# A change to a kernel

A Trainium2 kernel in raw Bass. Each change is traced through the code before it is run; then its result is given, and at the end why.

## The inputs

From the reference program:

~~~python
kernel_name = 'mk_flamingo_gated_d2_seqx_r4_9e6c19'
~~~

The reference program's inputs, by name, type and shape:

~~~text
x: float32 [4, 512, 256]
ctx_2048: float32 [4, 512, 512]
g_xattn: float32 [2]
g_ffn: float32 [2]
L0_xattn_w_qkv: float32 [768, 256]
L0_xattn_w_proj: float32 [256, 256]
L0_xattn_b_proj: float32 [256]
L0_ffn_Win: float32 [256, 64]
L0_ffn_bin_: float32 [64]
L0_ffn_W1: float32 [64, 16]
L0_ffn_b1: float32 [64, 16]
L0_ffn_W2: float32 [64, 16]
L0_ffn_b2: float32 [64]
L0_ffn_Wout: float32 [64, 256]
L0_ffn_bout: float32 [256]
L1_xattn_Wq: float32 [256, 1024]
L1_xattn_Wkv: float32 [512, 2048]
L1_xattn_null_kv: float32 [2, 64]
L1_xattn_Wout: float32 [1024, 256]
L1_xattn_ln_scale: float32 [256]
L1_xattn_ln_bias: float32 [256]
L1_ffn_Wg: float32 [256, 8]
L1_ffn_bg: float32 [8]
L1_ffn_W1: float32 [8, 256, 1024]
L1_ffn_W2: float32 [8, 1024, 256]
L1_ffn_W3: float32 [8, 256, 1024]
~~~

## The kernel

This version passes the check below. Parts that the changes do not touch are left out, as marked.

~~~python
from contextlib import ExitStack
import concourse.bass as bass
from concourse import mybir
F32 = mybir.dt.float32
F32R = mybir.dt.float32r
U32 = mybir.dt.uint32
ALU = mybir.AluOpType
ACT = mybir.ActivationFunctionType
AX_X = mybir.AxisListType.X
P = 128
BANK = 512
LN_EPS = 1e-5
# ... lines 13 to 15 left out
class Shapes:
    def __init__(self, x, ctx, w_win, w_router, moe_w1, null_kv, wq1):
        self.B, self.N, self.D = x.shape
        self.M, self.C = ctx.shape[1], ctx.shape[2]
        self.TT = self.N // P
        self.T = self.B * self.TT
# ... lines 22 to 33 left out
class Norm:
# ... lines 35 to 37 left out
    def statistics(self, dve, rows, eps):
        for _ in self.statistics_steps(dve, rows, eps):
            pass
    def statistics_steps(self, dve, rows, eps):
        nc, n = self.nc, self.tiles
        dve.drain()
        for t in range(n):
            nc.vector.bn_stats(self.stats[:, t, :], rows(t))
        yield
        dve.drain()
        for t in range(n):
            nc.vector.bn_aggr(self.mv[:, t, :], self.stats[:, t, :])
        dve.drain()
        var, guess, half, tmp = (self.work[:, i, 0:n] for i in range(4))
        nc.vector.tensor_scalar(var, self.mv[:, 0:n, 1], 1.0, eps, ALU.mult, ALU.add)
        dve.drain()
        nc.vector.tensor_scalar(tmp.bitcast(U32), var.bitcast(U32), 1, None, ALU.logical_shift_right)
        nc.vector.tensor_scalar(half, var, -0.5, None, ALU.mult)
        dve.drain()
        nc.vector.tensor_scalar(guess.bitcast(U32), tmp.bitcast(U32), -1.0, float(RSQRT_MAGIC), ALU.mult, ALU.add)
        yield
        dve.drain()
        for _ in range(self.STEPS):
            nc.vector.tensor_tensor(tmp, guess, guess, ALU.mult)
            dve.drain()
            nc.vector.tensor_tensor(tmp, tmp, half, ALU.mult)
            dve.drain()
            nc.vector.scalar_tensor_tensor(out=guess, in0=tmp, scalar=1.5, in1=guess, op0=ALU.add, op1=ALU.mult)
            dve.drain()
        self.rstd = guess
        yield
    def apply(self, out, row, t):
        return self.nc.vector.tensor_scalar(out, row, self.mv[:, t, 0:1], self.work[:, 1, t:t + 1],
                                            ALU.subtract, ALU.mult)
def norm_rows(dve, norm, x, out, b, tiles, with_statistics=True):
    if with_statistics:
        norm.statistics(dve, lambda t: x[:, b * tiles + t, :], LN_EPS)
    for t in range(tiles):
        last = norm.apply(out[:, b * tiles + t, :], x[:, b * tiles + t, :], t)
    return last
def layer0(nc, s, g, bank, wide, dram):
    T, H, DH, N, D, B = s.TT, s.H, s.DH0, s.N, s.D, s.B
    ST = 64
    M_ROW = 2 * DH
    LAST = slice(M_ROW + 1, M_ROW + 1 + DH)
    HQ = 4
    QUADS = H // HQ
    NQ = B * QUADS
    SLOTS = 3
    KT = s.KT0
    NCTX = KT - T
    SCALE = float(DH) ** -0.5
    PT_RING = 6
    MAXES = HQ * T * 2
# ... lines 92 to 123 stand in the diff
    slots.update({(TAIL, 1, c): ("oT", B - 1, c) for c in range(2)})
    slots.update({(TAIL, 2, h): ("out", B - 1, h) for h in range(2)})
    slots.update({(TAIL, 3, c): ("xT2", B - 1, c) for c in range(2)})
    slots[TAIL, 4, 0] = ("sin", B - 1)
    slots.update({(TAIL, 5, h): ("ffn", B - 1, h) for h in range(2)})
    def read_by_dve(fill):
        return fill[0] in ("tok", "out", "ffn")
# ... lines 131 to 137 stand in the diff
            fill_bank[slots[at]] = START_BANKS[n % len(START_BANKS)]
        elif at[0] == TAIL:
            fill_bank[slots[at]] = TAIL_BANKS[n % len(TAIL_BANKS)]
        else:
            fill_bank[slots[at]] = MISC
        fill_before[slots[at]] = user.get(fill_bank[slots[at]])
        user[fill_bank[slots[at]]] = slots[at]
    first_users = {}
    for at in sorted(slots):
        if at[0] < 0:
            first_users[fill_bank[slots[at]]] = slots[at]
    with ExitStack() as ctx:
        def sb(name, shape, dt=F32):
            return ctx.enter_context(nc.sbuf_tensor("l0_" + name, shape, dt))
        def sem(name):
            return ctx.enter_context(nc.semaphore("l0_" + name))
        w_qkv = sb("w_qkv", [P, s.DC, 3 * D])
        w_proj = sb("w_proj", [P, s.DC, D])
        b_proj = sb("b_proj", [P, D])
        w_in = sb("w_in", [P, s.DC, P])
        w_out = sb("w_out", [P, D])
        b_out = sb("b_out", [P, D])
        b_in = sb("b_in", [P, 1])
        w1 = sb("w1", [P, 8])
        b1 = sb("b1", [P, 8])
        w2 = sb("w2", [P, 8])
        b2 = sb("b2", [P, 1])
        gates_raw = sb("gates_raw", [P, 4])
        raw = sb("raw", [P, T + KT, D])
        v_raw = sb("v_raw", [P, KT, D])
        xn = sb("xn", [P, T, D])
        xT = sb("xT", [P, s.DC, N])
        ffn_xn = sb("ffn_xn", [P, T, D])
        ffn_xT = sb("ffn_xT", [P, s.DC, N])
        q_stack = sb("q_stack", [P, T, HQ, ST])
        k_stack = sb("k_stack", [P, KT, HQ, ST])
        kT = sb("kT", [P, SLOTS, 2, KT * P], F32R)
        qT = sb("qT", [P, SLOTS, HQ, N], F32R)
        v_ones = sb("v_ones", [P, SLOTS, KT, HQ, 2 * DH])
        max_cols = sb("max_cols", [P, T, P])
        tile_max = sb("tile_max", [P, 2, T, HQ, 2])
# ... lines 179 to 187 left out
        norm = Norm(nc, T, sb("stats", [P, T, 6]), sb("mv", [P, T, 2]), sb("work", [P, 4, T]))
        norm_ffn = Norm(nc, T, sb("ffn_stats", [P, T, 6]), sb("ffn_mv", [P, T, 2]), sb("ffn_work", [P, 4, T]))
        q_raw, k_raw = raw[:, 0:T, :], raw[:, T:T + KT, :]
        gates_loaded = sem("gates_loaded")
        gates_ready = sem("gates_ready")
        biases_loaded = sem("biases_loaded")
        biases_ready = sem("biases_ready")
        qkv_loaded = sem("qkv_loaded")
        loaded = sem("weights_loaded")
        x_loaded = [sem(f"x_loaded_{b}") for b in range(B)]
        ctx_k_loaded = sem("ctx_k_loaded")
        ctx_v_loaded = sem("ctx_v_loaded")
        filled = sem("constants_filled")
        xn_ready = sem("xn_ready")
        k_rounded = sem("k_rounded")
        k_dup = sem("k_dup")
        q_rounded = sem("q_rounded")
        q_dup = sem("q_dup")
        v_ready = sem("v_ready")
        misc_psum = sem("misc_psum")
        misc_act = sem("misc_read_act")
        misc_dve = sem("misc_read_dve")
        max_psum = sem("max_psum")
        max_read = sem("max_read")
        negmax = sem("negmax")
        rows_dve = sem("rows_dve")
        s_psum = sem("s_psum")
        exp_done = sem("exp_done")
        pv_done = sem("pv_done")
        pv_copied = sem("pv_copied")
        bias_added = sem("bias_added")
        xn2_ready = sem("xn2_ready")
        unit_ready = sem("unit_ready")
        unit_used = sem("unit_used")
        def tokens(b):
            return g["x"][:, b * T:(b + 1) * T, :]
        def heads_of(src, quad):
            return src[:, :, quad * HQ * DH:(quad + 1) * HQ * DH].rearrange("p t (h d) -> p t h d", h=HQ)
        def maxes(q, kt):
            first = MAXES * q + 4 * kt + MAX_AHEAD
            return [m for m in range(first, first + 4) if 0 <= m < MAXES * NQ]
# ... lines 229 to 234 stand in the diff
        with nc.Block() as block:
            @block.sync
            def _(sp):
                def load_tokens(b):
                    sp.dma_start(tokens(b), dram["x"][b].rearrange("(t p) n -> p t n", p=P)).then_inc(x_loaded[b], 16)
                def load_keys(b):
                    sp.dma_start(k_raw[:, 0:NCTX, :], dram["ctx"][b][:, 0:D].rearrange("(t p) n -> p t n", p=P)
                                 ).then_inc(ctx_k_loaded, 16)
                def load_values(b):
                    sp.dma_start(v_raw[:, 0:NCTX, :], dram["ctx"][b][:, D:2 * D].rearrange("(t p) n -> p t n", p=P)
                                 ).then_inc(ctx_v_loaded, 16)
                load_tokens(0)
                sp.dma_start(w_qkv[:], dram["w_qkvT"].rearrange("(c p) n -> p c n", p=P)).then_inc(qkv_loaded, 16)
                load_keys(0)
                load_values(0)
                sp.dma_start(b_proj[:], dram["b_proj"].partition_broadcast(P)).then_inc(biases_loaded, 16)
                sp.dma_start(b_out[:], dram["b_out"].partition_broadcast(P)).then_inc(biases_loaded, 16)
                for b in range(1, B):
                    load_tokens(b)
                sp.dma_start(w_proj[:], dram["w_projT"].rearrange("(c p) n -> p c n", p=P)).then_inc(loaded, 16)
                for half in range(2):
                    sp.dma_start(w_in[:, :, half * s.FM:(half + 1) * s.FM],
                                 dram["w_in"].rearrange("(c p) n -> p c n", p=P)).then_inc(loaded, 16)
                    rows = slice(half * s.FM, (half + 1) * s.FM)
                    sp.dma_start(w_out[rows, :], dram["w_out"]).then_inc(loaded, 16)
                    sp.dma_start(b_in[rows, :], dram["b_in"].unsqueeze(1)).then_inc(loaded, 16)
                    for dst, src in ((w1, "w1"), (b1, "b1"), (w2, "w2")):
                        sp.dma_start(dst[rows, :], dram[src][:, 8 * half:8 * half + 8]).then_inc(loaded, 16)
                sp.wait_ge(filled, 1)
                sp.dma_start(b2[0:s.FM, :], dram["b2"].unsqueeze(1)).then_inc(loaded, 16)
                for b in range(1, B):
                    sp.wait_ge(k_dup, b * QUADS)
                    load_keys(b)
                    sp.wait_ge(v_ready, b * QUADS)
                    load_values(b)
            @block.tensor
            def _(pe):
                def wait_read(fill):
                    pe.wait_ge(misc_dve if read_by_dve(fill) else misc_act, read_no[fill])
                    if fill[0] == "max":
                        pe.wait_ge(rows_dve, fill[1] + 1)
                def max_scores(m):
                    q, h, t, half = max_of(m)
                    if m % MAXES == 0:
# ... lines 279 to 296 stand in the diff
                    for i in range(2):
                        last = nc.tensor.matmul(bank(2 * (n % 2) + i), kT[:, q % SLOTS, c, kt * P:(kt + 1) * P],
                                                qT[:, q % SLOTS, 2 * c + i, :], start=True, stop=True)
                    last.then_inc(s_psum, 1)
                def weigh_values(q, kt):
                    n = 2 * (q * KT + kt)
                    pe.wait_ge(exp_done, n + 2)
                    if kt == 0:
                        pe.wait_ge(v_ready, q + 1)
                        if q >= 1:
                            pe.wait_ge(pv_copied, q)
                        else:
                            wait_read(first_users[O_BANK])
                    for j in range(HQ):
                        last = nc.tensor.matmul(bank(O_BANK)[32 * j:32 * j + 32, :], v_ones[:, q % SLOTS, kt, j, :],
                                                probs[:, (n + j // 2) % PT_RING, j % 2, :],
                                                start=(kt == 0), stop=(kt == KT - 1), tile_position=(0, 32 * j),
                                                skip_group_check=True)
                    last.then_inc(pv_done, 1)
                def transposes(out, sources):
                    for i, src in enumerate(sources):
                        last = nc.tensor.transpose(out[:, i * P:(i + 1) * P], src, g["ident"][:])
                    return last
                def fill(at):
                    if at not in slots:
                        return
                    what = slots[at]
                    kind, (x, y) = what[0], (what[1:] + (0,))[0:2]
                    out = bank(fill_bank[what])
                    if fill_before[what] is not None:
                        wait_read(fill_before[what])
                    if kind == "k":
                        if y == 0:
                            pe.wait_ge(filled, 1)
                            pe.wait_ge(k_dup, x + 1)
                        last = transposes(out, [k_stack[:, 2 * y + k, 2 * c:2 * c + 2, :].rearrange("p h r -> p (h r)")
                                                for c in range(2) for k in range(2)])
                    elif kind == "q":
                        if y == 0:
                            pe.wait_ge(q_dup, x + 1)
# ... lines 337 to 344 left out
                    elif kind == "xT":
# ... lines 346 to 348 left out
                    elif kind == "qk":
                        if y == 0:
                            pe.wait_ge(misc_act, read_no["xT", x, s.DC - 1])
                            if x == 0:
                                pe.wait_ge(qkv_loaded, 16)
                        for c in range(s.DC):
                            last = nc.tensor.matmul(out, xT[:, c, y * P:(y + 1) * P], w_qkv[:, c, 0:2 * D],
                                                    start=(c == 0), stop=(c == s.DC - 1))
                    elif kind == "v":
                        for t in range(2):
                            for c in range(s.DC):
                                last = nc.tensor.matmul(out[:, t * D:(t + 1) * D], xT[:, c, (2 * y + t) * P:(2 * y + t + 1) * P],
# ... lines 361 to 374 left out
                    elif kind == "xT2":
                        pe.wait_ge(xn2_ready, (x + 1) * T)
                        last = transposes(out, [ffn_xn[:, t, y * P:(y + 1) * P] for t in range(T)])
                    elif kind == "sin":
                        pe.wait_ge(misc_act, read_no["xT2", x, s.DC - 1])
# ... lines 380 to 404 left out
                weigh_values(NQ - 1, KT - 1)
                pe.wait_ge(exp_done, 2 * NQ * KT)
                pe.wait_ge(max_read, MAXES * NQ)
# ... lines 408 to 411 left out
            def _(act):
# ... lines 413 to 418 left out
                def keep_sums(q):
# ... lines 420 to 422 left out
                    nc.scalar.activation(pv[:], bank(O_BANK), ACT.Copy).then_inc(pv_copied, 1)
                def read_fill(at):
# ... lines 425 to 430 left out
                    if kind == "k":
                        if x >= SLOTS and y == 0:
                            act.wait_ge(s_psum, 2 * KT * (x - SLOTS + 1))
                        last = nc.scalar.activation(kT[:, x % SLOTS, :, 2 * y * P:2 * (y + 1) * P],
                                                    src.rearrange("p (c n) -> p c n", c=2), ACT.Copy)
                    elif kind == "q":
                        if x == 0 and y == 0:
                            act.wait_ge(filled, 1)
                        for i in range(2):
                            rows = slice(i * ST, (i + 1) * ST)
                            last = nc.scalar.activation(qT[rows, x % SLOTS, 2 * y + i, :], src[rows, :], ACT.Copy)
                    elif kind == "max":
                        for h in range(2):
                            row = row_of(h)
                            last = nc.scalar.activation(qT[row:row + 1, x % SLOTS, h, :], src[32 * h:32 * h + 1, :], ACT.Copy)
                    elif kind == "xT":
                        last = nc.scalar.activation(xT[:, y, :], src, ACT.Copy)
                    elif kind == "qk":
# ... lines 449 to 460 left out
                    elif kind == "xT2":
# ... lines 462 to 467 left out
                def unit(b, i):
                    k = 8 * b + i
                    if i == 0:
                        act.wait_ge(misc_act, read_no["sin", b])
# ... lines 472 to 475 left out
                for i in range(2):
                    for j, name in enumerate(("g_xattn", "g_ffn")):
# ... lines 478 to 481 left out
                for q, kt in steps:
# ... lines 483 to 490 left out
                    for i, at in enumerate(UNIT_AT):
                        if b >= 1 and at == (r, kt):
                            unit(b - 1, i)
                keep_sums(NQ - 1)
                for at in sorted(slots):
                    if at[0] == TAIL:
                        read_fill(at)
                        if slots[at][0] == "sin":
                            for i in range(8):
                                unit(B - 1, i)
            @block.gpsimd
            def _(pool):
                def add_bias(b, bias, n):
# ... lines 504 to 506 left out
                        pool.wait_ge(misc_dve, read_no["out", b, 1])
                    for t in range(T):
                        nc.gpsimd.tensor_tensor(x_bias[:, t, :], tokens(b)[:, t, :], bias[:], ALU.add).then_inc(bias_added, 1)
                nc.gpsimd.memset(g["ident"][:], 0.0)
                nc.gpsimd.memset(b2[:], 0.0)
                pool.drain()
                nc.gpsimd.affine_select(out=g["ident"][:], in_=g["ident"][:], compare_op=ALU.not_equal, fill=1.0,
                                        base=0, pattern=[[-1, P]], channel_multiplier=1)
                nc.gpsimd.memset(max_cols[:], 0.0)
                nc.gpsimd.memset(qT[:].bitcast(F32), 0.0).then_inc(filled, 1)
                nc.gpsimd.memset(v_ones[:], 1.0)
                pool.drain()
                for q in range(NQ + 1):
                    b, r = divmod(q - 2, QUADS)
                    if q < NQ:
                        quad = q % QUADS
                        pool.wait_ge(q_rounded, q + 1)
                        nc.gpsimd.tensor_copy(q_stack[:, :, :, DH:2 * DH], q_stack[:, :, :, 0:DH])
                        nc.gpsimd.tensor_tensor(q_stack[:, :, :, LAST], heads_of(q_raw, quad), q_stack[:, :, :, 0:DH],
                                                ALU.subtract).then_inc(q_dup, 1)
                        pool.wait_ge(k_rounded, q + 1)
                        nc.gpsimd.tensor_copy(k_stack[:, :, :, LAST], k_stack[:, :, :, 0:DH])
                        nc.gpsimd.tensor_tensor(k_stack[:, :, :, DH:2 * DH], heads_of(k_raw, quad), k_stack[:, :, :, 0:DH],
                                                ALU.subtract).then_inc(k_dup, 1)
                        if quad == 0:
                            pool.wait_ge(ctx_v_loaded, 16 * (q // QUADS + 1))
                            pool.wait_ge(misc_act, read_no["v", q // QUADS, 1])
                        if q >= SLOTS:
                            pool.wait_ge(pv_done, KT * (q - SLOTS + 1))
                        nc.gpsimd.tensor_copy(v_ones[:, q % SLOTS, :, :, 0:DH], heads_of(v_raw, quad)).then_inc(v_ready, 1)
                    if q == 0:
                        pool.wait_ge(biases_ready, 1)
                    if b >= 1 and r == 0:
                        add_bias(b - 1, b_proj, 0)
                    if b >= 1 and r == 1:
                        add_bias(b - 1, b_out, 1)
                add_bias(B - 1, b_proj, 0)
                add_bias(B - 1, b_out, 1)
            @block.vector
            def _(dve):
# ... lines 547 to 553 stand in the diff
                    dve.drain()
                    nc.vector.tensor_reduce(out=max_cols[:, :, 0:P:32].bitcast(F32R), in_=tile_max[:, q % 2],
                                            axis=AX_X, op=ALU.max, negate=True).then_inc(negmax, 1)
                def place_rows(q):
                    fill = ("max", q)
                    dve.wait_ge(misc_psum, fill_no[fill] + 1)
                    for h in range(2, HQ):
                        row = row_of(h)
                        last = nc.vector.tensor_copy(qT[row:row + 1, q % SLOTS, h, :],
                                                     bank(fill_bank[fill])[32 * h:32 * h + 1, :])
                    last.then_inc(rows_dve, 1)
                def round_keys(q):
                    b, quad = divmod(q, QUADS)
                    if quad == 0:
                        dve.wait_ge(ctx_k_loaded, 16 * (b + 1))
                        dve.wait_ge(misc_act, read_no["qk", b, T - 1])
                    if q >= 1:
                        dve.wait_ge(misc_psum, fill_no["k", q - 1, 3] + 1)
                    nc.vector.tensor_copy(k_stack[:, :, :, 0:DH].bitcast(F32R), heads_of(k_raw, quad)).then_inc(k_rounded, 1)
                def round_queries(q):
                    b, quad = divmod(q, QUADS)
                    if quad == 0:
                        dve.wait_ge(misc_act, read_no["qk", b, T - 1])
                    if q >= 1:
                        dve.wait_ge(misc_psum, fill_no["q", q - 1, 1] + 1)
                    nc.vector.tensor_copy(q_stack[:, :, :, 0:DH].bitcast(F32R), heads_of(q_raw, quad)).then_inc(q_rounded, 1)
                def normalize(q):
                    b, quad = divmod(q, QUADS)
                    fill = ("tok", q)
                    if b >= 1 and quad == 0:
                        dve.wait_ge(misc_psum, fill_no["oT", b - 1, s.DC - 1] + 1)
                    dve.wait_ge(misc_psum, fill_no[fill] + 1)
                    o = bank(fill_bank[fill]).rearrange("p (t j d) -> p t j d", t=T, j=HQ)
                    nc.vector.reciprocal(recip[:], o[:, :, :, DH])
                    dve.drain()
                    for t in range(T):
                        last = nc.vector.tensor_tensor(o_tok[:, t, HQ * quad:HQ * (quad + 1), :], o[:, t, :, 0:DH],
                                                       recip[:, t, :].unsqueeze(2).to_broadcast([P, HQ, DH]), ALU.mult)
                    last.then_inc(misc_dve, 1)
                def add_result(kind, b, h, gate, n):
                    fill = (kind, b, h)
                    dve.wait_ge(misc_psum, fill_no[fill] + 1)
                    dve.wait_ge(bias_added, (2 * b + n) * T + 2 * h + 2)
                    for t in range(2):
                        x_t = tokens(b)[:, 2 * h + t, :]
                        last = nc.vector.scalar_tensor_tensor(out=x_t, in0=bank(fill_bank[fill])[:, t * D:(t + 1) * D],
                                                              scalar=gate, in1=x_bias[:, 2 * h + t, :], op0=ALU.mult,
                                                              op1=ALU.add)
                    last.then_inc(misc_dve, 1)
                def add_attention(b, h):
                    add_result("out", b, h, g["gates"][:, 0:1], 0)
                def add_ffn(b, h):
                    add_result("ffn", b, h, g["gates"][:, 1:2], 1)
                def norm_tokens(b):
                    for t in range(T):
                        norm.apply(xn[:, t, :], tokens(b)[:, t, :], t).then_inc(xn_ready, 1)
                def norm_rows2(b):
                    for t in range(T):
                        norm_ffn.apply(ffn_xn[:, t, :], tokens(b)[:, t, :], t).then_inc(xn2_ready, 1)
                def weigh_unit(b, i):
                    k = 8 * b + i
                    dve.wait_ge(unit_ready, k + 1)
                    if i == 0:
                        if b >= 1:
                            dve.wait_ge(misc_psum, fill_no["ffn", b - 1, 1] + 1)
                        else:
                            dve.wait_ge(loaded, 16 * 14)
                        nc.vector.tensor_scalar(gated[:], units[:, 0, :], w2[:, 0:1], b2[:, 0:1], ALU.mult,
                                                ALU.add).then_inc(unit_used, 1)
                    else:
                        dve.drain()
                        nc.vector.scalar_tensor_tensor(out=gated[:], in0=units[:, i % 2, :], scalar=w2[:, i:i + 1],
                                                       in1=gated[:], op0=ALU.mult, op1=ALU.add).then_inc(unit_used, 1)
                chain = {}
                def piece(q, kt):
                    b, r = divmod(q, QUADS)
                    if kt == 2 and q >= 1:
# ... lines 631 to 648 stand in the diff
                            chain["ffn"] = norm_ffn.statistics_steps(dve, lambda t: tokens(b - 1)[:, t, :], LN_EPS)
                        if kt in (0, 1, 3):
                            next(chain["ffn"])
                        if kt == 4:
                            norm_rows2(b - 1)
                    for i, at in enumerate(UNIT_AT):
                        if b >= 1 and at == (r, kt):
# ... lines 656 to 663 stand in the diff
                for _ in norm.statistics_steps(dve, lambda t: tokens(0)[:, t, :], LN_EPS):
                    pass
                norm_tokens(0)
                nc.vector.memset(k_stack[:], 0.0)
                nc.vector.memset(q_stack[:], 0.0)
                dve.drain()
                nc.vector.memset(k_stack[:, :, :, M_ROW:M_ROW + 1], 1.0)
                dve.wait_ge(gates_ready, 1)
                dve.wait_ge(biases_loaded, 32)
                nc.vector.tensor_scalar(b_proj[:], b_proj[:], g["gates"][:, 0:1], None, ALU.mult)
                nc.vector.tensor_scalar(b_out[:], b_out[:], g["gates"][:, 1:2], None, ALU.mult).then_inc(biases_ready, 1)
                for q, kt in steps:
                    ahead = maxes(q, kt)
                    for m in ahead[0:3]:
                        take_max(m)
                    piece(q, kt)
                    for m in ahead[3:4]:
                        take_max(m)
                    late_piece(q, kt)
                normalize(NQ - 1)
                for h in range(2):
                    add_attention(B - 1, h)
                for _ in norm_ffn.statistics_steps(dve, lambda t: tokens(B - 1)[:, t, :], LN_EPS):
                    pass
                norm_rows2(B - 1)
                for i in range(8):
                    weigh_unit(B - 1, i)
                for h in range(2):
                    add_ffn(B - 1, h)
def layer1(nc, s, g, bank, wide, dram):
    T, H, DH, N, D = s.TT, s.H, s.DH1, s.N, s.D
    PAIRS = H // 2
    KT = s.KT1
    SCALE = float(DH) ** -0.5
    GROUPS = s.B * PAIRS
    LAST = PAIRS - 1
    MISC, O_BANK = 7, 6
    O_RING = PAIRS + 2
    ident, x_resid, gates, routed = g["ident"], g["x"], g["gates"], g["routed"][:, :, 0:s.D]
    slots = {}
    for i in range(-3, GROUPS):
# ... lines 705 to 719 left out
        if b + 1 < s.B and p == 5:
            late = {c: ("xT", b + 1, c) for c in range(s.DC)}
        if b + 1 < s.B and p == 6:
            late = {0: ("null", b + 1), 1: ("v", b + 1, 0, 0)}
        if b + 1 < s.B and p == 7:
            late = {y: ("v", b + 1, 0, 1 + y) for y in range(2)}
        if b + 1 == s.B and p == 7:
            late[0] = ("null_probs", b)
        slots.update({(i, 3, y): fill for y, fill in late.items()})
    def read_by_dve(fill):
        return fill[0] in ("k", "null") or fill[0] == "xT" and fill[2] == 1
    fills = [slots[at] for at in sorted(slots)]
    fill_no = {fill: n for n, fill in enumerate(fills)}
    read_no = {fill: sum(read_by_dve(f) == read_by_dve(fill) for f in fills[:n + 1]) for n, fill in enumerate(fills)}
    with ExitStack() as ctx:
        def sb(name, shape, dt=F32):
            return ctx.enter_context(nc.sbuf_tensor("l1_" + name, shape, dt))
        def sem(name):
            return ctx.enter_context(nc.semaphore(name))
# ... lines 739 to 750 left out
        xT = sb("xT", [P, s.DC, N])
# ... lines 752 to 769 left out
        norm = Norm(nc, T, stats, mv, work)
# ... lines 771 to 800 left out
        def tokens(b):
            return x_resid[:, b * T:(b + 1) * T, :]
# ... lines 803 to 807 left out
        with nc.Block() as block:
            @block.sync
            def _(sp):
# ... lines 811 to 817 left out
                for b in range(1, s.B):
# ... lines 819 to 821 left out
            def _(pe):
# ... lines 823 to 834 left out
                def project_queries(i):
# ... lines 836 to 838 left out
                    for c in range(s.DC):
                        last = nc.tensor.matmul(bank(MISC), wq[:, c, p * P:(p + 1) * P], xT[:, c, :],
                                                start=(c == 0), stop=(c == s.DC - 1))
                    return last
                def project_keys(i, chunks):
# ... lines 844 to 848 left out
                    for c in chunks:
                        last = nc.tensor.matmul(bank(MISC), wk[:, c, p * P:(p + 1) * P], ctxT[:, c, :],
                                                start=(c == 0), stop=(c == s.CC - 1))
                    return last
                def values(b, half, kt):
                    if b == 0 and half == 0 and kt == 0:
                        pe.wait_ge(wv_loaded, 16)
                    for c in range(s.CC):
                        last = nc.tensor.matmul(bank(MISC), ctxT[:, c, kt * P:(kt + 1) * P],
                                                wv[:, c, half * BANK:(half + 1) * BANK],
                                                start=(c == 0), stop=(c == s.CC - 1))
                    return last
                def transpose_tokens(b, c):
                    pe.wait_ge(xn_ready, (b + 1) * T)
                    for t in range(T):
                        last = nc.tensor.transpose(bank(MISC)[:, t * P:(t + 1) * P], rows[:, t, c * P:(c + 1) * P], ident[:])
                    return last
                def null_scores(b):
                    if b == 0:
                        pe.wait_ge(w_null_ready, 1)
                    for t in range(T):
                        for c in range(s.DC):
                            last = nc.tensor.matmul(bank(MISC)[:, t * H:(t + 1) * H], xT[:, c, t * P:(t + 1) * P],
                                                    w_null[:, c, :], start=(c == 0), stop=(c == s.DC - 1))
                    return last
                def null_values():
                    pe.wait_ge(wo_loaded, 16)
                    pe.wait_ge(null_v_ready, 1)
                    for p in range(PAIRS):
                        last = nc.tensor.matmul(bank(MISC)[:, 0:D], null_v_cols[:, p * P:(p + 1) * P], wo[:, p, :],
                                                start=(p == 0), stop=(p == PAIRS - 1))
                    return last
                def transpose_null(b):
                    pe.wait_ge(null_cols_ready, b + 1)
                    for t in range(T):
                        last = nc.tensor.transpose(bank(MISC)[:, t * P:(t + 1) * P], null_cols[:, t, :], ident[:])
# ... lines 885 to 889 left out
                def fill(at):
# ... lines 891 to 905 left out
                    elif kind == "xT":
# ... lines 907 to 913 left out
                    else:
                        if rest[1] == 0:
                            pe.wait_ge(o_read, (rest[0] + 1) * PAIRS)
                        last = project_output(bank(MISC)[:, 0:D], *rest)
# ... lines 918 to 929 left out
                def weigh_values(i, kt):
# ... lines 931 to 937 left out
                    for j in range(2):
                        h = 2 * p + j
                        last = nc.tensor.matmul(bank(O_BANK)[j * DH:(j + 1) * DH, :], v_sb[:, kt, h * DH:(h + 1) * DH],
# ... lines 941 to 960 left out
                pe.wait_ge(misc_act, read_no["null_probs", s.B - 1])
                for t in range(T):
                    project_output(bank(t)[:, 0:D], s.B - 1, t).then_inc(out_psum, 1)
            @block.scalar
            def _(act):
# ... lines 966 to 982 left out
                def read_fill(at):
# ... lines 984 to 988 left out
                    if kind == "q":
# ... lines 990 to 992 left out
                        last = nc.scalar.activation(q_sb[:, i % 2, :], bank(MISC), ACT.Copy)
                    elif kind == "v":
                        b, half, kt = rest
                        if b >= 1:
                            act.wait_ge(pv_done, KT * PAIRS * b - (KT * PAIRS // 2 if half == 0 else 0))
                        last = nc.scalar.activation(v_sb[:, kt, half * BANK:(half + 1) * BANK], bank(MISC), ACT.Copy)
                    elif kind == "xT":
                        last = nc.scalar.activation(xT[:, rest[1], :], bank(MISC), ACT.Copy)
                    elif kind == "w_null_v":
                        last = nc.scalar.activation(w_null_v[:], bank(MISC)[:, 0:D], ACT.Copy)
                    elif kind == "null_probs":
                        last = nc.scalar.activation(null_pT[:], bank(MISC), ACT.Copy)
                    else:
                        last = nc.scalar.activation(rows[:, rest[1], :], bank(MISC)[:, 0:D], ACT.Copy)
# ... lines 1007 to 1014 left out
                def keep_result(i):
# ... lines 1016 to 1019 left out
                    nc.scalar.activation(oT[:, i % O_RING, :], bank(O_BANK), ACT.Copy).then_inc(o_read, 1)
# ... lines 1021 to 1032 left out
            def _(pool):
                nc.gpsimd.memset(null_cols[:], 0.0).then_inc(filled, 1)
                def add_bias(b):
                    x_b = tokens(b)
# ... lines 1037 to 1045 left out
                for b in range(s.B):
# ... lines 1047 to 1049 left out
                scale_output(s.B - 1)
            @block.vector
            def _(dve):
                def maxima(i, t):
                    n = i * T + t
                    dve.wait_ge(s_psum, n + 1)
                    nc.vector.reduce_max(row_max[:, t, :], wide(2 * (t % 2)).rearrange("p (j m) -> p j m", j=2), AX_X)
# ... lines 1057 to 1070 left out
                def read_fill(at):
# ... lines 1072 to 1076 left out
                    if kind == "k":
# ... lines 1078 to 1080 left out
                        last = nc.vector.tensor_copy(k_sb[:, i % 2, :], bank(MISC))
                    elif kind == "xT":
                        last = nc.vector.tensor_copy(xT[:, rest[1], :], bank(MISC))
                    else:
                        b = rest[0]
                        last = nc.vector.tensor_scalar(s_null[:, b % 2], bank(MISC)[:, 0:T * H].rearrange(
                            "p (t h) -> p t h", t=T), -SCALE, None, ALU.mult)
                    last.then_inc(misc_dve, 1)
                def token_statistics(b):
                    return norm.statistics_steps(dve, lambda t: tokens(b)[:, t, :], LN_EPS)
                def output_statistics(source):
                    return norm_out.statistics_steps(dve, source, LN_OUT_EPS)
                def norm_tokens(b, some):
                    for t in some:
                        norm.apply(rows[:, t, :], tokens(b)[:, t, :], t).then_inc(xn_ready, 1)
                def route_tokens(b, some):
                    for t in some:
                        norm.apply(routed[:, b * T + t, :], tokens(b)[:, t, :], t)
# ... lines 1099 to 1101 left out
                def add_output(b, some):
                    for t in some:
                        dve.wait_ge(bias_added, b * T + t + 1)
                        dve.wait_ge(scaled, b * T + t + 1)
                        nc.vector.tensor_tensor(tokens(b)[:, t, :], tokens(b)[:, t, :], rows[:, t, :], ALU.add)
# ... lines 1107 to 1117 left out
                def prepare_w_null():
                    dve.wait_ge(wq_loaded, 16)
                    dve.wait_ge(small_loaded, 16 * 5)
                    for c in range(s.DC):
# ... lines 1122 to 1124 left out
                        last = nc.vector.reduce_sum(w_null[:, c, :], w_null_tmp, AX_X)
                        dve.drain()
                    last.then_inc(w_null_ready, 1)
                def prepare_null_v():
                    dve.wait_ge(misc_psum, last_fill("xT", 0, 1))
# ... lines 1130 to 1137 left out
                def extra(b, p, r):
# ... lines 1139 to 1147 left out
                    if b + 1 < s.B:
                        if at == (1, 0):
                            steps["tokens"] = token_statistics(b + 1)
                        if p == 1 and r < 3:
                            next(steps["tokens"])
# ... lines 1153 to 1193 left out
                add_output(s.B - 1, range(T))
def experts(nc, s, g, bank, dram, out):
    T, D, E, N, B = s.T, s.D, s.E, s.N, s.B
    TB = s.TT
# ... lines 1198 to 1213 left out
    with ExitStack() as ctx:
        def sb(name, shape, dt=F32):
            return ctx.enter_context(nc.sbuf_tensor("moe_" + name, shape, dt))
        def sem(name):
            return ctx.enter_context(nc.semaphore(name))
# ... lines 1219 to 1225 left out
        before = sb("before", [P, E, E])
# ... lines 1227 to 1252 left out
        norm = Norm(nc, TB, stats, mv, work)
# ... lines 1254 to 1268 left out
        with ExitStack() as inner:
            xT = inner.enter_context(nc.sbuf_tensor("moe_xT", [P, s.DC, T * P], F32))
            cmp = inner.enter_context(nc.sbuf_tensor("moe_cmp", [P, T, E, E], F32))
            tie = inner.enter_context(nc.sbuf_tensor("moe_tie", [P, T, E, E], F32))
            with nc.Block() as block:
# ... lines 1274 to 1302 left out
                def _(dve):
                    for b in range(NB):
                        if b == NB - 1:
                            norm_rows(dve, norm, g["x"], xn[:, :, 0:D], b, TB).then_inc(xn_ready, 1)
                        dve.wait_ge(xT_psum, 2 * b + 2)
                        nc.vector.tensor_copy(xT[:, 1, b * N:(b + 1) * N], bank(2 * (b % 2) + 1)).then_inc(xT_dve, 1)
# ... lines 1309 to 1313 left out
                def _(act):
                    for b in range(NB):
                        act.wait_ge(xT_psum, 2 * b + 1)
                        nc.scalar.activation(xT[:, 0, b * N:(b + 1) * N], bank(2 * (b % 2)), ACT.Copy).then_inc(xT_act, 1)
                @block.tensor
                def _(pe):
                    def logits_of(blocks):
# ... lines 1321 to 1323 left out
                        for t in range(blocks[0] * TB, (blocks[-1] + 1) * TB):
                            for c in range(s.DC):
                                last = nc.tensor.matmul(bank(4)[:, t * E:(t + 1) * E], xT[:, c, t * P:(t + 1) * P],
# ... lines 1327 to 1341 left out
            with nc.Block() as block:
                @block.vector
                def _(dve):
# ... lines 1345 to 1357 left out
                    nc.vector.reduce_sum(rank[:], cmp[:], AX_X)
# ... lines 1359 to 1364 left out
                    nc.vector.reduce_max(top[:, 0, :], logits[:], AX_X)
                    dve.drain()
                    nc.vector.reduce_sum(top[:, 1, :], work8[:], AX_X)
# ... lines 1368 to 1393 left out
                    nc.vector.reduce_sum(n_tiles[:, 0, 1:E + 1], full[:], AX_X)
# ... lines 1395 to 1406 left out
                    nc.vector.reduce_sum(tile_expert[:], past[:], AX_X)
# ... lines 1408 to 1414 left out
                    for k in range(TOP):
                        nc.vector.reduce_sum(slot[:, k, :], chosen[:, k], AX_X)
# ... lines 1417 to 1470 left out
        with nc.Block() as block:
# ... lines 1472 to 1501 left out
            def _(pe):
# ... lines 1503 to 1511 left out
                def up(k):
# ... lines 1513 to 1516 left out
                    for n in range(2):
                        for c in range(s.DC):
                            hi, lo = w13_hi[:, k % SPLITS, n * s.DC + c, :], w13_lo[:, k % SPLITS, n * s.DC + c, :]
                            for j, (w, x_part) in enumerate(((hi, xs_hi), (hi, xs_lo), (lo, xs_hi))):
# ... lines 1521 to 1523 left out
                def down(k):
# ... lines 1525 to 1530 left out
                    for h in range(HALVES):
                        rows_h = slice(h * P, (h + 1) * P)
                        for j, (h_part, w) in enumerate(((hid_hi, hi), (hid_hi, lo), (hid_lo, hi))):
# ... lines 1534 to 1685 left out
def flamingo(nc, dram, out):
    s = Shapes(dram["x"], dram["ctx"], dram["w_in"], dram["w_router"], dram["moe_w1"], dram["null_kv"], dram["wq"])
    with ExitStack() as ctx:
        def sb(name, shape, dt=F32):
            return ctx.enter_context(nc.sbuf_tensor(name, shape, dt))
        psum = ctx.enter_context(nc.psum_tensor("psum", [P, 8 * BANK], F32))
        def bank(i):
            return psum[:, i * BANK:(i + 1) * BANK]
# ... lines 1694 to 1724 left out
~~~

## The check

Each version is built for the chip and then run in the instruction-level simulator with its race detector on. The run must end, and the outputs must be finite and agree with the reference within bounds. A version can fail by a data race, a semaphore race, a deadlock, NaN or inf, wrong values, a read of memory that it has not written, or a refusal by the build. The simulator fills memory that was never written with NaN and refuses most reads of bytes that still belong to an earlier tile.

## Change 1, to the kernel above

~~~diff
--- before.py
+++ after.py
@@ -92,32 +92,34 @@
     MAX_AHEAD = MAXES + 12
     MISC, O_BANK = 7, 6
     TAIL = NQ + 1
-    UNIT_AT = ((2, 1), (2, 3), (2, 4), (2, 4), (2, 5), (2, 6), (2, 7), (3, 0))
+    UNIT_AT = ((2, 3), (2, 4), (2, 4), (2, 5), (2, 6), (2, 7), (3, 0), (3, 0))
     slots = {}
     for q in range(-QUADS, NQ):
         b, r = divmod(q, QUADS)
         if 0 <= q + 2 < NQ:
-            slots[q, 0, 0] = ("q", q + 2, 0)
-            for k, at in enumerate(((1, 0), (2, 1), (3, 0), (4, 0))):
-                slots[(q,) + at] = ("k", q + 2, k)
+            slots.update({(q, kt, 0): ("k", q + 2, k) for k, kt in enumerate((0, 1, 3, 4))})
             slots[q, 5, 0] = ("q", q + 2, 1)
         if 0 <= q + 1 < NQ:
             slots[q, 6, 0] = ("max", q + 1)
+        if 0 <= q + 3 < NQ:
+            slots[q, 7, 0] = ("q", q + 3, 0)
         if q >= 1:
             slots[q, 1, 1] = ("tok", q - 1)
         if b + 1 < B and r == 0:
-            slots.update({(q, 7, c): ("xT", b + 1, c) for c in range(2)})
+            slots[q, 7 if b == 0 else 2, 1] = ("xT", b + 1, 0)
         if b + 1 < B and r == 1:
-            slots.update({(q, kt, 1): ("qk", b + 1, t) for t, kt in enumerate((0, 3, 4, 5))})
+            slots[q, 0, 1] = ("xT", b + 1, 1)
+            slots.update({(q, 2 + t, 1): ("qk", b + 1, t) for t in range(T)})
         if b + 1 < B and r == 2:
-            slots.update({(q, 3 + h, 1): ("v", b + 1, h) for h in range(2)})
+            slots.update({(q, (5 if b < 0 else 3) + h, 1): ("v", b + 1, h) for h in range(2)})
         if b >= 1 and r == 0:
             slots.update({(q, 3 + c, 1): ("oT", b - 1, c) for c in range(2)})
-            slots.update({(q, 5 + h, 1): ("out", b - 1, h) for h in range(2)})
+            slots.update({(q, 5 + 2 * h, 1): ("out", b - 1, h) for h in range(2)})
         if b >= 1 and r == 1:
-            slots.update({(q, 7, c): ("xT2", b - 1, c) for c in range(2)})
+            slots[q, 7, 1] = ("xT2", b - 1, 0)
         if b >= 1 and r == 2:
-            slots[q, 0, 1] = ("sin", b - 1)
+            slots[q, 0, 1] = ("xT2", b - 1, 1)
+            slots[q, 2, 1] = ("sin", b - 1)
         if b >= 1 and r == 3:
             slots.update({(q, 3 + h, 1): ("ffn", b - 1, h) for h in range(2)})
     slots[TAIL, 0, 0] = ("tok", NQ - 1)
@@ -131,7 +133,7 @@
     fills = [slots[at] for at in sorted(slots)]
     fill_no = {fill: n for n, fill in enumerate(fills)}
     read_no = {fill: sum(read_by_dve(f) == read_by_dve(fill) for f in fills[:n + 1]) for n, fill in enumerate(fills)}
-    START_BANKS, TAIL_BANKS = (MISC, O_BANK, 0, 1, 2, 3), (0, 1, 2, 3, 4, 5)
+    START_BANKS, TAIL_BANKS, FIRST_BANKS = (MISC, O_BANK), (0, 1, 2, 3, 4, 5), (4, 5, 0, 1, 2, 3)
     fill_bank, fill_before, user = {}, {}, {}
     for n, at in enumerate(sorted(slots)):
         if at[0] < 0:
@@ -229,6 +231,8 @@
         def max_of(m):
             h, part = divmod(m % MAXES, 2 * T)
             return m // MAXES, h, part // 2, part % 2
+        def max_bank(m):
+            return FIRST_BANKS[m % len(FIRST_BANKS)] if m < MAXES else 4 + m % 2
         def row_of(h):
             return (h % 2) * ST + M_ROW
         steps = [(q, kt) for q in range(-QUADS, NQ) for kt in range(KT)]
@@ -279,18 +283,16 @@
                         pe.wait_ge(misc_act, read_no["k", q, 3])
                     if m % MAXES == MAXES // 2:
                         pe.wait_ge(misc_act, read_no["q", q, 1])
-                    if m >= 2:
-                        pe.wait_ge(max_read, m - 1)
-                    nc.tensor.matmul(bank(4 + m % 2), qT[:, q % SLOTS, h, t * P:(t + 1) * P],
+                    ring = len(FIRST_BANKS) if m < MAXES else 2
+                    if m >= ring:
+                        pe.wait_ge(max_read, m - ring + 1)
+                    nc.tensor.matmul(bank(max_bank(m)), qT[:, q % SLOTS, h, t * P:(t + 1) * P],
                                      kT[:, q % SLOTS, h // 2, half * BANK:(half + 1) * BANK],
                                      start=True, stop=True).then_inc(max_psum, 1)
                 def scores(q, kt, c):
                     n = 2 * (q * KT + kt) + c
                     if n >= 2:
                         pe.wait_ge(exp_done, n - 1)
-                    else:
-                        for i in range(2):
-                            wait_read(first_users[2 * c + i])
                     if kt == 0 and c == 0:
                         pe.wait_ge(misc_act, read_no["max", q])
                         pe.wait_ge(rows_dve, q + 1)
@@ -547,7 +549,7 @@
                 def take_max(m):
                     q, h, t, half = max_of(m)
                     dve.wait_ge(max_psum, m + 1)
-                    nc.vector.reduce_max(tile_max[:, q % 2, t, h, half:half + 1], bank(4 + m % 2), AX_X).then_inc(max_read, 1)
+                    nc.vector.reduce_max(tile_max[:, q % 2, t, h, half:half + 1], bank(max_bank(m)), AX_X).then_inc(max_read, 1)
                 def negate_max(q):
                     if q >= 1:
                         dve.wait_ge(misc_psum, fill_no["max", q - 1] + 1)
@@ -631,18 +633,19 @@
                         normalize(q - 1)
                     if kt == 5 and 0 <= q + 1 < NQ:
                         negate_max(q + 1)
+                    if kt == 6 and 0 <= q + 3 < NQ:
+                        round_queries(q + 3)
                     if kt == 6 and 0 <= q + 1 < NQ:
                         place_rows(q + 1)
-                    if kt == 6 and 0 <= q + 3 < NQ:
-                        round_queries(q + 3)
                     if kt == 7 and 0 <= q + 3 < NQ:
                         round_keys(q + 3)
-                    if r == 3 and b + 2 < B and kt in (1, 3, 4):
+                    if (r == 3 and 0 <= b < B - 2 or q == 0) and kt in (1, 3, 4):
+                        n = b + 2 if r == 3 else 1
                         if kt == 1:
-                            dve.wait_ge(x_loaded[b + 2], 16)
-                            chain["tokens"] = norm.statistics_steps(dve, lambda t: tokens(b + 2)[:, t, :], LN_EPS)
+                            dve.wait_ge(x_loaded[n], 16)
+                            chain["tokens"] = norm.statistics_steps(dve, lambda t: tokens(n)[:, t, :], LN_EPS)
                         next(chain["tokens"])
-                    if r == 0 and 0 <= b < B - 1 and kt == 3:
+                    if r == 0 and 0 <= b < B - 1 and kt == (6 if b == 0 else 0):
                         norm_tokens(b + 1)
                     if r == 1 and b >= 1:
                         if kt == 0:
@@ -656,8 +659,8 @@
                             weigh_unit(b - 1, i)
                 def late_piece(q, kt):
                     b, r = divmod(q, QUADS)
-                    if b >= 1 and r == 0 and kt in (5, 6):
-                        add_attention(b - 1, kt - 5)
+                    if b >= 1 and r == 0 and kt in (5, 7):
+                        add_attention(b - 1, (kt - 5) // 2)
                     if b >= 1 and r == 3 and kt in (3, 4):
                         add_ffn(b - 1, kt - 3)
                 dve.wait_ge(x_loaded[0], 16)
~~~

### Trace

1. The diff, hunk by hunk.
   - `UNIT_AT` moves to later steps. In `slots`, `("k",x,0..3)` goes to kt 0, 1, 3, 4 with index 0, and `("q",x,0)` goes from (x-2,0,0) to (x-3,7,0). xT, qk, the first v, out 1, xT2 and sin also move.
   - `START_BANKS` shrinks to (7, 6). `FIRST_BANKS` = (4,5,0,1,2,3) is new.
   - `max_bank(m)` gives maxima below MAXES six banks.
   - `max_scores` waits by ring length. `scores` loses its `first_users` waits on banks 0 to 3. `take_max` reads `max_bank(m)`.
   - `round_queries` goes before `place_rows`. The statistics of batch 1 move from q=-1 to q=0. `norm_tokens` runs at kt 6 for b=0, else kt 0.
   - The second `add_attention` moves from kt 6 to kt 7.

2. Shapes. The xT code uses two chunks, and the slots and steps fit T=4, KT=8, QUADS=4. MAXES = 4·4·2 = 32 and MAX_AHEAD = 44. Then m=0 falls at (-2,5), m=31 at (-1,4) and m=32 at (-1,5).

3. Do any slot keys collide?
   - Index 0 holds k at kt 0, 1, 3, 4, q at 5 and 7, and max at 6.
   - Index 1, r=0, b=0: tok 1 (from q=1), xT 7. For b>=1: tok 1, xT 2, oT 3 and 4, out 5 and 7.
   - r=1: xT 0, tok 1, qk 2 to 5, xT2 7.
   - r=2: xT2 0, tok 1, sin 2, v 3 and 4; for b<0, v 5 and 6.
   - r=3: tok 1, ffn 3 and 4.
   No key is written twice. `("q",x,0)` is made for q=-3 to NQ-4, so x covers 0 to NQ-1.

4. The max ring. For m=0 to 5 the banks are 4,5,0,1,2,3 with no wait. No start fill uses them now. m=6 waits `max_read` >= 1, so bank 4 has been read. m=31 is in bank 5 and waits for 26, which covers m=25, its last user. m=32 has ring 2, bank 4, and waits for 31; the last user of bank 4 was m=30, count 31. m=33 waits for 32 and bank 5 was m=31. The reader uses the same `max_bank(m)`. The ring change closes.

5. Can `scores(0,0,0)` overwrite bank 0 or 1 while a maximum is being read? The last users of banks 0 to 3 are m=26 to 29. `scores` still waits `pe.wait_ge(misc_act, read_no["max", q])` and `rows_dve` >= 1. `rows_dve` is incremented by `place_rows(0)` at (-1,6), on the Vector queue behind every `take_max` below 32 and behind the drain of `negate_max(0)`. PE has also waited `max_read` >= 32 for m=33. Scores n=1, banks 2 and 3, follow on the same queue. The removed waits concerned start fills that no longer use those banks.

6. `first_users[O_BANK]` is still filled, since START_BANKS contains 6. In the tail `user.get` is None for banks 0 to 5 at first; the waits on `exp_done` 2·NQ·KT and `max_read` MAXES·NQ are printed at the end of the PE loop. The code between them and the tail fills is left out, but it is unchanged.

7. The moved query fill. At (x-3,6) `round_queries(x)` waits for `("q",x-1,1)`, placed at (x-3,5,0). For x a multiple of 4 it also waits for the last qk, now at (x-3,5,1). Both come earlier. Pool then raises `q_dup` to x+1. Its previous iteration needs `pv_done` 8(x-3), quads up to x-4. For x-1=4b it needs `("v",b,1)` at (x-3,4,1), or (-2,6,1) for b=0. All precede the PE fill at (x-3,7,0). For x-1=4b+2 the `b_proj` bias addition needs nothing printed later; for x-1=4b+3 it waits for out 1 at (4b,7,1), and x-3=4b+1. No cycle appears.

8. Does the ACT write of `qT[rows, x % SLOTS, 2 * y + i, :]` at (x-3,7,0) hit scores of quad x-3, the same slot? The branch has no `s_psum` wait. With y=0 it writes heads 0 and 1, and only `scores(q,kt,0)` reads those, via `2 * c + i`. The last such read is c=0 at kt=7. The exponential of that c=0 tile, if ahead of `read_fill` with index 0, orders the write. The ACT loop body is left out and so is the PE order. The printed head indices agree with that use: heads 2 and 3 are rewritten only at (x-2,5). No printed line shows a race.

9. Is `q_stack` rewritten early? The next `round_queries(x+1)` at (x-2,6) waits for `("q",x,1)`, so both fills have finished reading. `q_raw` is rewritten by qk from (4b+1,2,1), later than before, and quad 4b+3 was rounded at (4b,6).

10. Statistics. At q=0, n=1, three `next` calls at kt 1, 3, 4 meet three yields. The closure holds its own call's `n`. `norm_tokens(1)` at kt 6 precedes xT at (0,7,1). For b>=1 the statistics are made at r=3 of the prior batch, `norm_tokens` at kt 0, xT at (4b,2,1). `xn` was last transposed at (4b-3,0,1); Vector has since waited a later `misc_psum` in `place_rows` at (4b-1,6). Its `mv` is not replaced before use.

11. Can PE and Vector block on tok? Up to q=13 the fill after tok was k at (q,2,1). Up to q=13 it is now xT, qk or sin at (q,2,1), or k at (q,3,0): the same position or later. The maximum fill at (q,6,0) is followed at the earliest by (q,7,0), which needs `place_rows` in step 6. `round_queries` in front of it waits only for fill (q,5,0) and, for a new batch, qk at (q,5,1).

12. Out 1 at (q,7,1) is read in `late_piece` kt 7, after all four maxima. The next fill is (q+1,0,0). The order of reads on `misc_dve` stays tok, out 0, out 1. The ffn statistics at (4b+1,0) begin with a drain after both additions. `bias_added` comes from Pool iteration 4b+2, ready once quad 4b-1 is weighed.

13. xT2 at (4b+1,7,1) follows `norm_rows2` at kt 4; sin at (4b+2,2,1) precedes unit 0 at (2,3). Units 6 and 7 at (3,0) are produced and used in order, and ffn comes at (3,3).

14. Every printed path keeps an ordering wait. The riskiest access is the early `qT` write of step 8, closed as far as shown by the split of heads between c=0 and c=1. The removed bank waits are closed by `rows_dve` and `max_read`. The forecast is that the version passes, with the hidden ACT order as the remaining doubt.

Verdict before the run: it passes the check (chance of passing: 80 in 100).

### Result

The version passed the check. It also gave the right result on a Trainium2 chip.

## Why change 1 passed

A near version deadlocked:

~~~text
DeadlockException: Deadlock detected!
simulate(): machine quiescent with 62 timeline(s) still parked — deadlock:
  core 0 I-171: parked on SemWait { wait: SyncWait { sync_type: semaphore, id: 117, ant_name: Some("l0_q_dup"), wait_mode: sem_ge_imm, wait_value: Some(2), wait_reg: None }, receive_overhead_ns: 29 }
  core 0 I-3715: parked on SemWait { wait: SyncWait { sync_type: semaphore, id: 119, ant_name: Some("l0_misc_psum"), wait_mode: sem_ge_imm, wait_value: Some(14), wait_reg: None }, receive_overhead_ns: 8 }
~~~

From that version to this one:

~~~diff
--- before.py
+++ after.py
@@ -112,5 +112,5 @@
             slots.update({(q, 2 + t, 1): ("qk", b + 1, t) for t in range(T)})
         if b + 1 < B and r == 2:
-            slots.update({(q, (6 if b < 0 else 3) + h, 1): ("v", b + 1, h) for h in range(2)})
+            slots.update({(q, (5 if b < 0 else 3) + h, 1): ("v", b + 1, h) for h in range(2)})
         if b >= 1 and r == 0:
             slots.update({(q, 3 + c, 1): ("oT", b - 1, c) for c in range(2)})
~~~

The tightest place is the first Pool iteration. `slots[q, 7, 0] = ("q", q + 3, 0)` puts `("q",1,0)` at (-2,7,0), where the tensor queue waits `q_dup` >= 2. Pool makes that second increment only after its iteration q=0. That iteration contains `pool.wait_ge(misc_act, read_no["v", q // QUADS, 1])`, so `("v",0,1)` must be filled and read first. `(5 if b < 0 else 3) + h` places it at (-2,6,1), ahead of (-2,7,0).

With 6 in place of 5 it falls at (-2,7,1), behind the fill that waits for it. The tensor queue then waits for Pool, Pool for the Scalar read of `("v",0,1)`, and Scalar for a fill the tensor queue has not reached.

The message fits. I-171 is parked on `l0_q_dup` >= 2. In the near version seven fills precede q=-2, five k and q fills follow, then `("v",0,0)` is number 12 and `("q",1,0)` number 13, so `l0_misc_psum` >= 14 waits for `("q",1,0)`. I-3715 is likely the Scalar read of it; the message names no engine, and that wait is left out.

The rule comes from the code: fills issue in `sorted(slots)` order, and no fill may wait on a later one. The near version on a chip: not run. This version gave right results on a chip.

The trace in hindsight. The forecast was right. Step 7 decided it: it ties the moved query fill to `("v",b,1)` and gives "(-2,6,1) for b=0", before (-2,7,0). It leaves out how narrow the margin is.

Step 8 is false twice. "only `scores(q,kt,0)` reads those": `max_scores` also reads `qT` for every head, 0 and 1 included. "heads 2 and 3 are rewritten only at (x-2,5)": `place_rows(x)` writes rows of them at (x-1,6).

Step 8 rests on the left-out Scalar loop and tensor order; step 6 partly on left-out tensor lines. The pass with the race detector settles the `qT` doubt for the simulator. The chip result shows right values in that run and does not by itself prove the order.

To carry over. When a fill on an in-order queue is moved earlier, follow the semaphore it waits on through every wait of the producer's previous iteration, for the first batch with its special positions, and check that each needed fill sorts before it.
